# A change to a kernel

A Trainium2 kernel in raw Bass. Each change is traced through the code before it is run; then its result is given, and at the end why.

## The inputs

From the reference program:

~~~python
kernel_name = 'mk_flamingo_gated_d1_seqx_r4_1289a8'
~~~

The reference program's inputs, by name, type and shape:

~~~text
x: float32 [32, 128, 256]
ctx_1024: float32 [32, 128, 256]
g_xattn: float32 [1]
g_ffn: float32 [1]
L0_xattn_w: float32 [1, 1, 256]
L0_xattn_u: float32 [1, 1, 256]
L0_ffn_clip_x: float32 [1]
L0_ffn_clip_down: float32 [1]
L0_ffn_w_gate: float32 [704, 256]
L0_ffn_w_up: float32 [704, 256]
L0_ffn_w_down: float32 [256, 704]
~~~

## The kernel

This version passes the check below. Parts that the changes do not touch are left out, as marked.

~~~python
from contextlib import ExitStack
import concourse.bass as bass
from concourse import mybir
ALU = mybir.AluOpType
ACT = mybir.ActivationFunctionType
AX = mybir.AxisListType
F32 = mybir.dt.float32
BF16 = mybir.dt.bfloat16
I8 = mybir.dt.int8
P = 128
QMAX = 127.0
EPS = 1e-5
def wait(engine, semaphore, value):
    if isinstance(value, int) and value <= 0:
        return
    engine.wait_ge(semaphore, value)
def gated_rwkv_ffn(nc, x, ctx_kv, g_xattn, g_ffn, w, u, clip_x, clip_down, w_gate, w_up, w_down, out):
    SEQS, T, C = x.shape
    I = w_gate.shape[0]
    CH = C // P
    GS = 4
    GROUPS = SEQS // GS
    UNIT = GS * T
    GC = GS * C
    TOK = SEQS * T
    KI = I // P
    IR = I - KI * P
    KA = KI + 1
    BT = 1024
    BLOCKS = TOK // BT
    HB = KI * BT + BT // 2
    CK = 8
    CHUNKS = C // CK
    PAIRS = CHUNKS // 2
    CG = C // P
    LAGS = 2 * T - 1
    SLOTS = 6
    BANKS = 6
    HALF = CK * SEQS
    assert T == P and IR == P // 2 and UNIT == 512 and CH == 2 and 2 * HALF == 512 and CG == 2
    with ExitStack() as stack:
        def sb(name, shape, dt=F32):
            return stack.enter_context(nc.sbuf_tensor(name, shape, dt))
        def sem(name):
# ... lines 45 to 51 stand in the diff
        w_scale = sb("w_scale", [P, 2, KA])
        ident = sb("ident", [P, P])
        ident_b = sb("ident_b", [P, P], BF16)
# ... lines 55 to 67 stand in the diff
        w_intb = sb("w_intb", [P, WC], BF16)
        ekp = hidden[:, 0:2 * SEQS * C]
        ek, pk = [ekp.rearrange("p (c q b) -> p q c b", q=2, b=SEQS)[:, q, :, :] for q in range(2)]
        at = 2 * SEQS * C
        ring = [hidden[:, at + i * GC:at + (i + 1) * GC] for i in range(SLOTS)]
# ... lines 73 to 92 stand in the diff
        silu_even = [silu_out[:, 0, :], h8_space[:, 0:BT]]
        up_even = [up_out[:, :], h8_space[:, BT:2 * BT]]
# ... lines 95 to 102 stand in the diff
            before = 0 if b == 0 else KA + 2 * (b - 1)
            return before + (k + 1 if b == 0 else 1 + k // (KA // 2))
        EVEN = (KA + 1) // 2
        ODD = KA // 2
        SUMS = TOK // (2 * T)
        dve_sums = [n for n in range(SUMS) if n >= SUMS - 8 and n % 4 >= 2]
        pool_sums = [n for n in range(SUMS) if n not in dve_sums]
        def turned(g):
            return ps[:, 2 * (g % 3):2 * (g % 3) + 2, :].rearrange("p a n -> p (a n)")
        def group(tile, g):
            return tile[:, :, g * GS:(g + 1) * GS]
        names = ["g_x", "g_f", "clx", "cld", "tanh_x", "tanh_f", "sgx", "sgd", "s_x", "inv_x", "s_h", "inv_h",
                 "top", "out_scale"]
        S = {n: small[:, i:i + 1] for i, n in enumerate(names)}
# ... lines 117 to 119 left out
        top_all = small[:, 28:29]
        w_inv = sb("w_inv", [P, 2, KA])
        down_diag = sb("down_diag", [P, CH, P])
        mix_scale = sb("mix_scale", [P, 2, KA])
        bn1 = sb("bn1", [P, GS, 6])
        mv1 = sb("mv1", [P, SEQS, 2])
        ve1 = sb("ve1", [P, GS])
# ... lines 127 to 138 stand in the diff
            "ones_set", "ident_set", "flip_set", "lags_set", "lag_done", "lag_stored",
            "tanh_done", "clips_done", "prep",
# ... lines 141 to 149 stand in the diff
        ring_in = [sem(f"ring_in{i}") for i in range(SLOTS)]
        weights_in = s["gate_in"], s["up_in"], s["down_in"]
        block = stack.enter_context(nc.Block())
        x_v = x.rearrange("b t c -> t b c")
        ctx_v = ctx_kv.rearrange("b t c -> t b c")
# ... lines 155 to 162 stand in the diff
                sp.dma_start(S[name], src.rearrange("(a b) -> a b", a=1).broadcast_to([P, 1])) \
                    .then_inc(s[name + "_in"], 16)
            def load_ctx(g):
                if g >= SLOTS:
                    sp.wait_ge(s["ctx_back"], g - SLOTS + 1)
                sp.dma_start(ring[g % SLOTS].rearrange("p (b c) -> p b c", c=C),
                             ctx_v[:, g * GS:(g + 1) * GS, :]).then_inc(ring_in[g % SLOTS], 16)
            def load_x(g):
                sp.dma_start(seqs(x_all, g * GS, GS), x_v[:, g * GS:(g + 1) * GS, :]).then_inc(x_in[g], 16)
            def load_lags(j):
# ... lines 173 to 175 left out
                else:
                    sp.wait_ge(s["ab_done"], before - GROUPS + 1)
                src = bass.AP(lag_dram, j * CK * LAGS, [[1, P], [LAGS, CK], [1, T]])
                sp.dma_start(lag_tile(j), src).then_inc(ring_in[(GROUPS + j) % SLOTS], 16)
# ... lines 180 to 222 left out
        def _(pool):
# ... lines 224 to 228 left out
            for i, value in enumerate((-0.5, EPS, -1.0)):
                nc.gpsimd.memset(consts[:, i, :], value).then_inc(s["ones_set"], 1)
# ... lines 231 to 234 left out
            nc.gpsimd.tensor_copy(ident_b[:, :], ident[:, :]).then_inc(s["ident_set"], 1)
# ... lines 236 to 238 left out
            def rstd1(g):
                pool.wait_ge(s["mv1_done"], g + 1)
                mean, var = mv1[:, g * GS:(g + 1) * GS, 0], mv1[:, g * GS:(g + 1) * GS, 1]
                nr, mr = nr1[:, g * GS:(g + 1) * GS], mr1[:, g * GS:(g + 1) * GS]
                nc.gpsimd.tensor_tensor(ve1[:, :], var, consts[:, 1, :], ALU.add).then_inc(s["ve1_done"], 1)
                pool.wait_ge(s["ve1_done"], g + 1)
                nc.gpsimd.tensor_tensor(rs1[:, :], ve1[:, :], consts[:, 0, :], ALU.pow).then_inc(s["rs1_done"], 1)
# ... lines 246 to 289 stand in the diff
                nc.gpsimd.tensor_tensor(xs, xs, ffn[n // 4 % 2][:, n % 4, :], ALU.add).then_inc(s["sum_done"], 1)
        @block.scalar
        def _(act):
            act.wait_ge(s["g_x_in"], 16)
            nc.scalar.activation(S["tanh_x"], S["g_x"], ACT.Tanh).then_inc(s["tanh_done"], 1)
            nc.scalar.preload_act_table_set("natural_log_exp_and_others")
            def lag_weights():
# ... lines 297 to 303 left out
                nc.scalar.activation(lag_w[:, :, T - 1], wu[:, CG:2 * CG], ACT.Exp).then_inc(s["lag_done"], 1)
                act.wait_ge(s["lag_done"], CG + 1)
                act.dma_start(lag_dram[:, :], lag_w.rearrange("p i j -> p (i j)")).then_inc(s["lag_stored"], 16)
            def exp_k(g):
                act.wait_ge(s["ctx_back"], g + 1)
                nc.scalar.activation(group(ek, g), turned(g).rearrange("p (b c) -> p c b", c=C), ACT.Exp).then_inc(s["ek_done"], 1)
            def exp_z(g):
                if g in DVE_Z:
                    act.wait_ge(s["z1_done"], DVE_Z.index(g) + 1)
                    nc.scalar.activation(ez[:, :, g * GS:(g + 1) * GS],
                                         z1[:, DVE_Z.index(g) % 2, :].rearrange("p (b c) -> p c b", c=C),
                                         ACT.Exp).then_inc(s["ez_done"], 1)
                    return
                act.wait_ge(s["sc1_done"], g + 1)
                xs = seqs(x_all[:, :], g * GS, GS)
                for i in range(GS):
                    n = g * GS + i
# ... lines 321 to 345 stand in the diff
                for i in range(parts):
                    last = nc.scalar.activation(w_int[:, i * cols:(i + 1) * cols], w_nat[m][:, i * cols:(i + 1) * cols],
                                                ACT.Copy, scale=inverse[:, i:i + 1])
                last.then_inc(s["w_quant"], 1)
            def cast_weights(m):
                act.wait_ge(s["w_quant"], m + 1)
                wait(act, s["w_turned"], m)
                nc.scalar.activation(w_intb[:, :], w_int[:, :], ACT.Copy).then_inc(s["w_cast"], 1)
            def keep_weights(m):
                act.wait_ge(s["w_turned"], m + 1)
                banks = ps[:, TURN:TURN + 2, 0:KA * P // 2].bitcast(BF16)
                dst = (wgT[:, :, :], wuT[:, :, :], wdT[:, :, :].rearrange("p k (h n) -> p h k n", n=P))[m]
                if m == 2:
                    banks = banks.rearrange("p h (k n) -> p h k n", n=P)
                nc.scalar.activation(dst, banks, ACT.Copy).then_inc(s["w_stored"], 1)
            def exp_clips():
                act.wait_ge(s["clx_in"], 16)
                nc.scalar.activation(S["sgx"], S["clx"], ACT.Exp, scale=-1.0).then_inc(s["clips_done"], 1)
                act.wait_ge(s["cld_in"], 16)
                nc.scalar.activation(S["sgd"], S["cld"], ACT.Exp, scale=-1.0).then_inc(s["clips_done"], 1)
            def tanh_ffn():
                nc.scalar.preload_act_table(ACT.Silu)
                act.wait_ge(s["g_f_in"], 16)
                nc.scalar.activation(S["tanh_f"], S["g_f"], ACT.Tanh).then_inc(s["tanh_done"], 1)
            lag_weights()
            AHEAD = 5
            for g in range(GROUPS + AHEAD):
                if g < GROUPS:
                    exp_z(g)
# ... lines 375 to 381 stand in the diff
                    cast_weights(0)
                if m == 8:
                    keep_weights(0)
                    quantise_weights(1)
                    cast_weights(1)
                if m == 11:
                    keep_weights(1)
                    quantise_weights(2)
                    cast_weights(2)
                if m == 14:
# ... lines 392 to 413 stand in the diff
                    act.wait_ge(s["gate_done"], KA * b + k + 1)
                    if b == 0 and k == 0:
                        act.wait_ge(s["scale_x"], 1)
                    even = EVEN * b + k // 2
                    if k % 2 == 0:
                        wait(act, s["h_even"], even - 1)
                    else:
                        wait(act, s["h_odd"], ODD * (b + 1) + k // 2)
                    nc.scalar.activation(silu_out[:, 1, 0:cols] if k % 2 else silu_even[even % 2], banks[0],
                                         ACT.Silu, scale=mix_scale[:, 0, k:k + 1]).then_inc(s["silu_done"], 1)
                    if k % 2 == 0:
# ... lines 425 to 430 stand in the diff
                    if k == 0:
                        wait(act, s["down_done"], 4 * (b - 1))
                    cols = slice(k * BT, min(end * BT, HB))
                    nc.scalar.activation(hq[:, b % 2, cols], h8[:, b % 2, cols], ACT.Copy).then_inc(s["hq_done"], 1)
        @block.vector
        def _(dve):
            prep = [0]
            def link(ins):
                prep[0] += 1
                ins.then_inc(s["prep"], 1)
                dve.wait_ge(s["prep"], prep[0])
            def product(g):
                dve.wait_ge(s["ek_done"], g + 1)
                nc.vector.tensor_tensor(group(pk, g), group(ek, g), turned(g).rearrange("p (b c) -> p c b", c=C),
                                        ALU.mult).then_inc(s["pk_done"], 1)
            def weight_scales(m):
                dve.wait_ge(weights_in[m], 48 if m < 2 else 32)
                rows = w_nat[m].rearrange("p (k c) -> p k c", c=C if m < 2 else KA * P)
                scale, inverse = (w_scale[:, m, :], w_inv[:, m, :]) if m < 2 else (down_scale, down_inv)
                link(nc.vector.tensor_reduce(scale, rows, AX.X, ALU.max, apply_absolute_value=True))
                link(nc.vector.tensor_scalar(scale, scale, 1.0 / QMAX, None, ALU.mult))
                nc.vector.reciprocal(inverse, scale).then_inc(s["w_rec"], 1)
            def stats1(g):
                dve.wait_ge(x_in[g], 16)
                wait(dve, s["mv1_done"], g)
                xs = seqs(x_all[:, :], g * GS, GS)
                for i in range(GS):
                    last = nc.vector.bn_stats(bn1[:, i, :], xs[:, i, :])
                last.then_inc(s["bn1_done"], 1)
                dve.wait_ge(s["bn1_done"], g + 1)
                for i in range(GS):
                    last = nc.vector.bn_aggr(mv1[:, g * GS + i, :], bn1[:, i, :])
                last.then_inc(s["mv1_done"], 1)
            def normalise1(g):
                i = DVE_Z.index(g)
                dve.wait_ge(s["sc1_done"], g + 1)
                wait(dve, s["ez_done"], DVE_Z[i - 2] + 1 if i >= 2 else 0)
                for k in range(GS):
                    n = g * GS + k
# ... lines 470 to 513 stand in the diff
                    link(nc.vector.tensor_scalar(S[n], S[n], 1.0, None, ALU.add))
                    link(nc.vector.reciprocal(S[n], S[n]))
            def down_diagonals():
                for h in range(CH):
                    link(nc.vector.tensor_scalar(down_diag[:, h, :], ident[:, :], down_scale[:, h:h + 1], None,
                                                 ALU.mult))
            for g in range(GROUPS):
                stats1(g)
                if g - 1 in DVE_Z:
# ... lines 523 to 539 stand in the diff
                    weight_scales(1)
                if m == 9:
# ... lines 542 to 560 stand in the diff
                dve.wait_ge(s[prefix + "T"], 1)
# ... lines 562 to 576 stand in the diff
                cols = BT if k < KI else BT // 2
                dve.wait_ge(s["silu_done"], KA * b + k + 3)
                dve.wait_ge(s["up_done"], KA * b + k + 1)
                nc.vector.scalar_tensor_tensor(
                    hidden[:, bass.ds(b * HB + k * BT, cols)],
                    ps[:, 6:8, :].rearrange("p a n -> p (a n)")[:, 0:cols],
                    mix_scale[:, 1, k:k + 1], silu_out[:, 1, 0:cols], ALU.mult, ALU.mult).then_inc(s["h_odd"], 1)
            def peak(b, k):
                cols = BT if k < KI else BT // 2
                if k % 2:
                    dve.wait_ge(s["h_odd"], ODD * (b + 1) + k // 2 + 1)
                else:
# ... lines 589 to 599 stand in the diff
                peak(b, 1)
                multiply(b, 3)
                peak(b, 3)
# ... lines 603 to 612 stand in the diff
            def quantise_h(b):
                for k, end in pieces(b):
                    if k == 0:
                        wait(dve, s["hq_done"], piece(b - 2, KA - 1) if b >= 2 else 0)
                    last = min(end * BT, HB)
                    nc.vector.tensor_scalar(h8[:, b % 2, k * BT:last], hidden[:, b * HB + k * BT:b * HB + last],
                                            S["inv_h"], None, ALU.mult).then_inc(s["h8_done"], 1)
            quantise_h(0)
            dve.wait_ge(s["tanh_done"], 2)
            link(nc.vector.tensor_tensor(S["out_scale"], S["s_h"], S["tanh_f"], ALU.mult))
# ... lines 623 to 626 left out
            for b in range(BLOCKS):
                if b + 2 < BLOCKS:
                    quantise_h(b + 2)
                for i in range(4):
# ... lines 631 to 633 left out
                    nc.vector.tensor_tensor(ffn[b % 2][:, i, :].rearrange("p (j c) -> p j c", c=C),
                                            ps[:, 4 * (b % 2) + i, :].rearrange("p (j c) -> p j c", c=C),
                                            down_row[:, :, :], ALU.mult).then_inc(s["ffn_done"], 1)
                for n in [n for n in dve_sums if n // 4 == b]:
                    dve.wait_ge(s["ffn_done"], n + 1)
                    xs = x_all[:, n * 2 * C:(n + 1) * 2 * C]
                    nc.vector.tensor_tensor(xs, xs, ffn[b % 2][:, n % 4, :], ALU.add).then_inc(s["dve_sum_done"], 1)
        @block.tensor
        def _(pe):
            def reverse(g):
                pe.wait_ge(ring_in[g % SLOTS], 16 * (g // SLOTS + 1))
                wait(pe, s["pk_done"], g - 2)
                for i in range(2):
                    half = slice(i * GC // 2, (i + 1) * GC // 2)
                    last = nc.tensor.matmul(turned(g)[:, half], flip[:, :], ring[g % SLOTS][:, half], start=True, stop=True)
                last.then_inc(s["ctx_back"], 1)
            def accumulate(j):
                n = GROUPS + j
# ... lines 652 to 658 stand in the diff
                                            ekp[:, (j * CK + c) * 2 * SEQS:(j * CK + end) * 2 * SEQS], start=True, stop=True)
                last.then_inc(s["ab_done"], 1)
            def turn_weights(m):
                pe.wait_ge(s["w_cast"], m + 1)
                wait(pe, s["w_stored"], m)
                for h in range(CH):
                    bank = ps[:, TURN + h, 0:KA * P // 2].bitcast(BF16)
                    for k in range(KA):
# ... lines 667 to 684 stand in the diff
            for j in range(CHUNKS):
# ... lines 686 to 693 stand in the diff
                                    ident[:, :]).then_inc(s[prefix + "T"], 1)
# ... lines 695 to 703 stand in the diff
                        elif k % 2 == 0:
                            pe.wait_ge(s["up_kept"], EVEN * (b + 1) + k // 2)
# ... lines 706 to 725 stand in the diff
                last = nc.tensor.matmul(ps[:, 6, h * P:(h + 1) * P], ones[:, :], down_diag[:, h, :], start=True, stop=True)
            last.then_inc(s["row_ps"], 1)
            def down(b, sl):
                for first, end in pieces(b):
                    pe.wait_ge(s["hq_done"], piece(b, first))
                    for i in range(4):
                        if first == 0:
                            wait(pe, s["ffn_done"], 4 * (b - 2) + i + 1)
                        for k in range(first, end):
                            for j in range(2):
# ... lines 736 to 738 left out
                                else:
                                    rows_ = slice(IR, P) if t * P >= BT // 2 else slice(0, IR)
                                    col = KI * BT + t * P % (BT // 2)
                                    lhs, rhs = hq[rows_, sl, col:col + P], wdT[rows_, KI, :]
                                last = nc.tensor.matmul(ps[:, 4 * sl + i, j * C:(j + 1) * C], lhs, rhs,
# ... lines 744 to 766 left out
~~~

## The check

Each version is built for the chip and then run in the instruction-level simulator with its race detector on. The run must end, and the outputs must be finite and agree with the reference within bounds. A version can fail by a data race, a semaphore race, a deadlock, NaN or inf, wrong values, a read of memory that it has not written, or a refusal by the build. The simulator fills memory that was never written with NaN and refuses most reads of bytes that still belong to an earlier tile. The race detector takes semaphore waits and drains, with what follows from them, as order. Queue order serves between TensorE's matmuls and transposes, except in the row-tile case below; on another engine it does not order a compute instruction's write after an earlier compute instruction's read, whatever the distance. It also counts as data races, when nothing orders them, two engines on one PSUM bank and 32-partition quadrant, reads included; two matmuls from different row tiles of one tiling mode into one bank and quadrant; and two Pool instructions in which different Q7 cores both read or both write the same 16 partitions, the cores being counted from each operand's start partition. A wait on an engine's compute instruction covers its earlier compute instructions. Most reads of SBUF or PSUM bytes last written under another tensor's name are refused, padding included.

## Change 1, to the kernel above

~~~diff
--- before.py
+++ after.py
@@ -45,7 +45,7 @@
             return stack.enter_context(nc.semaphore(name))
         x_all = sb("x_all", [P, SEQS * C])
         z_t = sb("z_t", [P, CH, TOK])
-        xq = sb("xq", [P, 2, 2, CH, 512], BF16)
+        early = sb("early", [P, 4 * UNIT])
         wgT = sb("wgT", [P, CH, KA * P], BF16)
         wuT = sb("wuT", [P, CH, KA * P], BF16)
         wdT = sb("wdT", [P, KA, C], BF16)
@@ -55,13 +55,12 @@
         ones = sb("ones", [P, P])
         flip = sb("flip", [P, P])
         small = sb("small", [P, 64])
-        peaks = sb("peaks", [P, GROUPS])
         h_peaks = sb("h_peaks", [P, BLOCKS * KA])
         down_row = sb("down_row", [P, 2, C])
         silu_out = sb("silu_out", [P, 2, BT])
         up_out = sb("up_out", [P, BT])
         hidden = sb("hidden", [P, BLOCKS * HB])
-        x8 = sb("x8", [P, 2, CH, 512], I8)
+        lows = sb("lows", [P, UNIT])
         h8_space = sb("h8_space", [P, 2 * HB // 4])
         WC = KA * C
         w_int = sb("w_int", [P, WC], I8)
@@ -73,20 +72,23 @@
         assert at + SLOTS * GC <= BLOCKS * HB and CK * T == GC
         def lag_tile(j):
             return ring[(GROUPS + j) % SLOTS].rearrange("p (g t) -> p g t", t=T)
-        z_all = hidden[:, 0:SEQS * C]
         z_flat = z_t[:, :, :].rearrange("p h n -> p (h n)")
         ez = z_flat.rearrange("p (c b) -> p c b", b=SEQS)
         late = silu_out[:, :, :].rearrange("p s n -> p (s n)")
         den = h8_space[:, WC:WC + 2 * 512].rearrange("p (s n) -> p s n", s=2)
         rden = late[:, 0:2 * 512].rearrange("p (s n) -> p s n", s=2)
-        mixed = late[:, 2 * 512:4 * 512].rearrange("p (s c b) -> p s c b", s=2, b=SEQS)
+        num = late[:, 2 * 512:4 * 512].rearrange("p (s n) -> p s n", s=2)
         lnd = up_out[:, 0:512]
         DVE_Z = 0, 2, 4, 6
         z1 = late[:, 0:2 * GC].rearrange("p (s n) -> p s n", s=2)
         lag_w = up_out[:, 512:512 + CG * LAGS].rearrange("p (i j) -> p i j", i=CG)
         lag_row = down_row[:, :, :].rearrange("p j c -> p (j c)")[:, 0:LAGS]
-        xq_flat = xq[:, :, :, :, :].rearrange("p a b c d -> p (a b c d)").bitcast(F32)
-        w_nat = [xq_flat[:, 0:WC], h8_space[:, 0:WC], xq_flat[:, 0:WC]]
+        w_nat = [early[:, 0:WC], h8_space[:, 0:WC], early[:, 0:WC]]
+        highs = early[:, 3 * UNIT:4 * UNIT]
+        q8 = z_flat[:, TOK:TOK + TOK // 2].bitcast(I8)
+        QB = 4
+        qb = [z_flat[:, TOK + TOK // 2 + i * UNIT:TOK + TOK // 2 + (i + 1) * UNIT].bitcast(BF16) for i in range(QB)]
+        qT = z_flat[:, 0:TOK].bitcast(BF16).rearrange("p (h n) -> p h n", h=CH)
         hq = z_flat[:, 0:HB].bitcast(BF16).rearrange("p (s n) -> p s n", s=2)
         ffn = [tile.rearrange("p (s n) -> p s n", s=4) for tile in (z_flat[:, HB:HB + 4 * 512], late)]
         h8 = h8_space[:, :].bitcast(I8).rearrange("p (s n) -> p s n", s=2)
@@ -95,8 +97,16 @@
         lag_dram = nc.dram_tensor("lag_w", [P, CG * LAGS], F32, kind="Internal")
         ps = stack.enter_context(nc.psum_tensor("ps", [P, 8, 512], F32))
         TURN = 6
-        def z_bank(g):
-            return (2, 6, 0)[g % 3]
+        def turned_q(g):
+            return ps[:, 5 + 2 * (g % 2), :].bitcast(BF16).rearrange("p (h n) -> p h n", h=CH)
+        def pair_banks(m, q):
+            first = 2 * m % BANKS
+            banks = ps[:, first:first + 2, :].rearrange("p k n -> p (k n)")
+            return banks.rearrange("p (c q b) -> p q c b", q=2, b=SEQS)[:, q, :, :]
+        def by_sequence(tile, m):
+            return tile[:, m % 2, :].rearrange("p (c b) -> p b c", b=SEQS)
+        def pair_x(m):
+            return x_all[:, :].rearrange("p (b c) -> p b c", c=C)[:, :, 2 * m * CK:2 * (m + 1) * CK]
         def pieces(b):
             return [(k, k + 1) for k in range(KA)] if b == 0 else [(0, KA // 2), (KA // 2, KA)]
         def piece(b, k):
@@ -127,12 +137,15 @@
         rs1 = sb("rs1", [P, GS])
         nr1 = sb("nr1", [P, SEQS])
         mr1 = sb("mr1", [P, SEQS])
-        bn2 = sb("bn2", [P, SEQS, 2, 6])
-        mv2 = sb("mv2", [P, SEQS, 2])
-        ve2 = sb("ve2", [P, GS])
-        rs2 = sb("rs2", [P, SEQS])
-        nr2 = sb("nr2", [P, SEQS])
-        mr2 = sb("mr2", [P, SEQS])
+        PARTS = 3
+        part_pairs = [0, 8, 13, PAIRS]
+        bn2 = sb("bn2", [P, SEQS, 2 * PARTS, 3])
+        early_n = sb("early_n", [P, 4])
+        late_n = sb("late_n", [P, 3])
+        row = {n: sb("row_" + n, [P, SEQS])[:, :] for n in ("mean", "rs", "a", "b")}
+        for i, n in enumerate(("sum", "m2", "ln", "sq", "var", "hi", "lo", "peak")):
+            row[n] = up_out[:, 512 + i * SEQS:512 + (i + 1) * SEQS]
+        wide = up_out[:, 768:1024].rearrange("p (i n) -> p i n", i=2)
         consts = sb("consts", [P, 3, GS])
         s = {n: sem(n) for n in (
             "gate_in", "up_in", "down_in", "g_x_in", "g_f_in", "clx_in", "cld_in", "w_in", "u_in",
@@ -141,9 +154,9 @@
             "w_rec", "w_quant", "w_cast", "w_turned", "w_stored",
             "ctx_back", "ek_done", "pk_done", "ab_done", "den_done", "ln_done", "rden_done", "mix_done", "x1_done",
             "bn1_done", "mv1_done", "ve1_done", "rs1_done", "sc1_done", "z1_done", "ez_done",
-            "bn2_done", "mv2_done", "ve2_done", "rs2_done", "sc2_done", "z_done", "z_last", "zT", "z_kept", "peak_done",
+            "x1_last", "extremes_done", "num_done", "counts_set", "m2_done", "ln2_done", "rs2_done", "q8_done", "qb_done", "qT_done", "q_kept",
             "top_done", "topT",
-            "scale_x", "x8_done", "xq_done", "gate_done", "up_done", "silu_done", "up_kept", "h_even", "h_odd",
+            "scale_x", "gate_done", "up_done", "silu_done", "up_kept", "h_even", "h_odd",
             "hpeak_done", "h_top_done", "h_topT", "row_ps",
             "h8_done", "hq_done", "down_done", "ffn_done", "sum_done", "dve_sum_done", "out_done")}
         x_in = [sem(f"x_in{g}") for g in range(GROUPS)]
@@ -155,8 +168,6 @@
         out_v = out.rearrange("b t c -> t b c")
         def seqs(tile, first, n):
             return tile[:, first * C:(first + n) * C].rearrange("p (b c) -> p b c", c=C)
-        def half_bank(j, q):
-            return ps[:, j % BANKS, :].rearrange("p (c q b) -> p q c b", q=2, b=SEQS)[:, q, :, :]
         @block.sync
         def _(sp):
             def load_values(name, src):
@@ -246,44 +257,34 @@
                 pool.wait_ge(s["rs1_done"], g + 1)
                 nc.gpsimd.tensor_tensor(nr, rs1[:, :], consts[:, 2, :], ALU.mult)
                 nc.gpsimd.tensor_tensor(mr, rs1[:, :], mean, ALU.mult).then_inc(s["sc1_done"], 1)
-            def rstd2(g):
-                pool.wait_ge(s["mv2_done"], g + 1)
-                mean, var = mv2[:, g * GS:(g + 1) * GS, 0], mv2[:, g * GS:(g + 1) * GS, 1]
-                rs, nr, mr = [t[:, g * GS:(g + 1) * GS] for t in (rs2, nr2, mr2)]
-                nc.gpsimd.tensor_tensor(ve2[:, :], var, consts[:, 1, :], ALU.add).then_inc(s["ve2_done"], 1)
-                pool.wait_ge(s["ve2_done"], g + 1)
-                nc.gpsimd.tensor_tensor(rs, ve2[:, :], consts[:, 0, :], ALU.pow).then_inc(s["rs2_done"], 1)
-                pool.wait_ge(s["rs2_done"], 2 * g + 1)
-                nc.gpsimd.tensor_tensor(nr, rs, consts[:, 2, :], ALU.mult).then_inc(s["rs2_done"], 1)
-                pool.wait_ge(s["rs2_done"], 2 * g + 2)
-                nc.gpsimd.tensor_tensor(mr, nr, mean, ALU.mult).then_inc(s["sc2_done"], 1)
+            for i, n in enumerate((8 * CK, 8 * CK, 5 * CK, 5 * CK)):
+                nc.gpsimd.memset(early_n[:, i:i + 1], float(n))
+            for i, n in enumerate((26 * CK, 3 * CK, 3 * CK)):
+                last = nc.gpsimd.memset(late_n[:, i:i + 1], float(n))
+            last.then_inc(s["counts_set"], 1)
             def residual(m):
-                pool.wait_ge(s["mix_done"], 2 * m + 2)
-                xs = x_all[:, :].rearrange("p (b c) -> p b c", c=C)[:, :, 2 * m * CK:2 * (m + 1) * CK]
-                nc.gpsimd.tensor_tensor(xs, xs, mixed[:, m % 2, :, :].rearrange("p c b -> p b c"),
-                                        ALU.add).then_inc(s["x1_done"], 1)
+                pool.wait_ge(s["num_done"], m + 1)
+                pool.wait_ge(s["rden_done"], m + 1)
+                nc.gpsimd.tensor_tensor(num[:, m % 2, :], num[:, m % 2, :], rden[:, m % 2, :], ALU.mult).then_inc(s["mix_done"], 1)
+                pool.wait_ge(s["mix_done"], m + 1)
+                nc.gpsimd.tensor_tensor(pair_x(m), pair_x(m), by_sequence(num, m), ALU.add).then_inc(s["x1_done"], 1)
             for g in range(GROUPS):
                 rstd1(g)
-            for m in range(PAIRS):
+            for m in range(PAIRS - 1):
                 residual(m)
-            def normalise_last(g):
-                n = g * GS + GS - 1
-                pool.wait_ge(s["sc2_done"], g + 1)
-                nc.gpsimd.tensor_scalar(z_all[:, n * C:(n + 1) * C], x_all[:, n * C:(n + 1) * C], rs2[:, n:n + 1],
-                                        mr2[:, n:n + 1], ALU.mult, ALU.add).then_inc(s["z_last"], 1)
-            rstd2(0)
-            for g in range(GROUPS):
-                if g + 1 < GROUPS:
-                    rstd2(g + 1)
-                normalise_last(g)
-            with pool.Fori(0, BLOCKS // 2) as pair:
-                b = 2 * pair
-                for i in range(2 * EVEN):
-                    half, k = i // EVEN, 2 * (i % EVEN)
-                    pool.wait_ge(s["silu_done"], KA * (b + half) + k + 3)
-                    pool.wait_ge(s["up_kept"], EVEN * (b + 1) + i + 1)
-                    nc.gpsimd.tensor_tensor(hidden[:, bass.ds((b + half) * HB + k * BT, BT)], silu_even[i % 2],
-                                            up_even[i % 2], ALU.mult).then_inc(s["h_even"], 1)
+            def cast_q(g):
+                pool.wait_ge(s["q8_done"], g + 1)
+                wait(pool, s["qT_done"], g - QB + 1)
+                nc.gpsimd.tensor_copy(qb[g % QB], q8[:, g * GC:(g + 1) * GC]).then_inc(s["qb_done"], 1)
+            for b in range(BLOCKS):
+                for i in range(EVEN):
+                    k, even = 2 * i, EVEN * b + i
+                    pool.wait_ge(s["silu_done"], KA * b + k + 3)
+                    pool.wait_ge(s["up_kept"], even + EVEN + 1)
+                    nc.gpsimd.tensor_tensor(hidden[:, b * HB + k * BT:b * HB + (k + 1) * BT], silu_even[even % 2],
+                                            up_even[even % 2], ALU.mult).then_inc(s["h_even"], 1)
+                    if i < 2 and b + 1 < BLOCKS:
+                        cast_q(2 * (b + 1) + i)
             for n in pool_sums:
                 pool.wait_ge(s["ffn_done"], n + 1)
                 xs = x_all[:, n * 2 * C:(n + 1) * 2 * C]
@@ -321,25 +322,30 @@
                     last = nc.scalar.activation(ez[:, :, n], xs[:, i, :], ACT.Exp,
                                                 scale=nr1[:, n:n + 1], bias=mr1[:, n:n + 1])
                 last.then_inc(s["ez_done"], 1)
+            def numerator(m):
+                act.wait_ge(s["ab_done"], 2 * m + 2)
+                wait(act, s["x1_done"], m - 1)
+                nc.scalar.activation(num[:, m % 2, :].rearrange("p (c b) -> p c b", b=SEQS), pair_banks(m, 1), ACT.Copy,
+                                     scale=S["tanh_x"]).then_inc(s["num_done"], 1)
             def reciprocal(m):
-                act.wait_ge(s["den_done"], 2 * m + 2)
+                act.wait_ge(s["den_done"], m + 1)
                 wait(act, s["rden_done"], m)
                 nc.scalar.activation(lnd, den[:, m % 2, :], ACT.Ln).then_inc(s["ln_done"], 1)
                 act.wait_ge(s["ln_done"], m + 1)
-                wait(act, s["mix_done"], 2 * m - 2)
+                wait(act, s["mix_done"], m - 1)
                 nc.scalar.activation(rden[:, m % 2, :], lnd, ACT.Exp, scale=-1.0).then_inc(s["rden_done"], 1)
-            def normalise(g):
-                act.wait_ge(s["sc2_done"], g + 1)
-                xs = seqs(x_all[:, :], g * GS, GS)
-                for i in range(GS - 1):
-                    n = g * GS + i
-                    last = nc.scalar.activation(z_all[:, n * C:(n + 1) * C], xs[:, i, :], ACT.Identity,
-                                                scale=rs2[:, n:n + 1], bias=mr2[:, n:n + 1])
-                last.then_inc(s["z_done"], 1)
-            def keep_z(g):
-                act.wait_ge(s["zT"], g + 1)
-                nc.scalar.activation(z_t[:, :, g * UNIT:(g + 1) * UNIT], ps[:, z_bank(g):z_bank(g) + 2, :],
-                                     ACT.Copy).then_inc(s["z_kept"], 1)
+            def rstd2():
+                act.wait_ge(s["m2_done"], 1)
+                nc.scalar.activation(row["ln"], row["m2"], ACT.Ln, bias=consts[:, 1, 0:1],
+                                     scale=1.0 / C).then_inc(s["ln2_done"], 1)
+                act.wait_ge(s["ln2_done"], 1)
+                nc.scalar.activation(row["rs"], row["ln"], ACT.Exp, scale=-0.5).then_inc(s["rs2_done"], 1)
+            def cast_first(g):
+                act.wait_ge(s["q8_done"], g + 1)
+                nc.scalar.activation(qb[g % QB], q8[:, g * GC:(g + 1) * GC], ACT.Copy).then_inc(s["qb_done"], 1)
+            def keep_q(g):
+                act.wait_ge(s["qT_done"], g + 1)
+                nc.scalar.activation(qT[:, :, g * UNIT:(g + 1) * UNIT], turned_q(g), ACT.Copy).then_inc(s["q_kept"], 1)
             def quantise_weights(m):
                 act.wait_ge(s["w_rec"], m + 1)
                 cols, parts, inverse = (C, KA, w_inv[:, m, :]) if m < 2 else (KA * P, CH, down_inv)
@@ -375,7 +381,9 @@
                 if g >= AHEAD:
                     exp_k(g - AHEAD)
             act.wait_ge(s["lag_stored"], 16)
+            act.wait_ge(s["tanh_done"], 1)
             for m in range(PAIRS):
+                numerator(m)
                 reciprocal(m)
                 if m == 4:
                     quantise_weights(0)
@@ -392,22 +400,14 @@
                     keep_weights(2)
                 if m == 12:
                     exp_clips()
+            rstd2()
             tanh_ffn()
-            normalise(0)
-            for g in range(1, GROUPS):
-                normalise(g)
-                keep_z(g - 1)
-            def cast_x(b, sl):
-                for j in range(2):
-                    act.wait_ge(s["x8_done"], 2 * b + j + 1)
-                    wait(act, s["up_done"], KA * (b - 1))
-                    nc.scalar.activation(xq[:, sl, j, :, :], x8[:, j, :, :], ACT.Copy).then_inc(s["xq_done"], 1)
-            keep_z(GROUPS - 1)
-            cast_x(0, 0)
+            cast_first(0)
+            cast_first(1)
+            keep_q(0)
+            keep_q(1)
             for b in range(BLOCKS):
                 for k in range(KA):
-                    if k == 2 and b + 1 < BLOCKS:
-                        cast_x(b + 1, (b + 1) % 2)
                     cols = BT if k < KI else BT // 2
                     banks = [ps[:, 4 * (k % 2) + 2 * m:4 * (k % 2) + 2 * m + 2, :].rearrange("p a n -> p (a n)")[:, 0:cols]
                              for m in range(2)]
@@ -425,6 +425,9 @@
                         act.wait_ge(s["up_done"], KA * b + k + 1)
                         nc.scalar.activation(up_even[even % 2], banks[1], ACT.Copy,
                                              scale=mix_scale[:, 1, k:k + 1]).then_inc(s["up_kept"], 1)
+                    if k == 4 and b + 1 < BLOCKS:
+                        keep_q(2 * b + 2)
+                        keep_q(2 * b + 3)
             for b in range(BLOCKS):
                 for k, end in pieces(b):
                     act.wait_ge(s["h8_done"], piece(b, k))
@@ -470,44 +473,49 @@
                     last = nc.vector.tensor_scalar(z1[:, i % 2, k * C:(k + 1) * C], x_all[:, n * C:(n + 1) * C],
                                                    nr1[:, n:n + 1], mr1[:, n:n + 1], ALU.mult, ALU.add)
                 last.then_inc(s["z1_done"], 1)
-            def stats2(n, h):
-                return nc.vector.bn_stats(bn2[:, n, h, :], x_all[:, n * C + h * P:n * C + (h + 1) * P])
-            def early_stats(first, n):
-                dve.wait_ge(s["x1_done"], PAIRS // 2)
+            def stats2(part, first, n):
+                begin, end = part_pairs[part:part + 2]
+                at_, cols = begin * 2 * CK, (end - begin) * 2 * CK
+                dve.wait_ge(s["x1_done"], min(end, PAIRS - 1))
                 for i in range(first, first + n):
-                    stats2(i, 0)
-            def late_stats(g):
-                dve.wait_ge(s["x1_done"], PAIRS)
-                for i in range(GS):
-                    last = stats2(g * GS + i, 1)
-                last.then_inc(s["bn2_done"], 1)
-                dve.wait_ge(s["bn2_done"], g + 1)
-                for i in range(GS):
-                    last = nc.vector.bn_aggr(mv2[:, g * GS + i, :], bn2[:, g * GS + i, :, :].rearrange("p h n -> p (h n)"))
-                last.then_inc(s["mv2_done"], 1)
-            def denominator(j):
-                dve.wait_ge(s["ab_done"], j + 1)
-                if j == 0:
+                    last = nc.vector.bn_stats(bn2[:, i, 2 * part:2 * part + 2, :].rearrange("p s f -> p (s f)"),
+                                              x_all[:, i * C + at_:i * C + at_ + cols])
+                return last
+            def merge(first, n, counts, mean, m2):
+                means, squares = bn2[:, :, first:first + n, 1], bn2[:, :, first:first + n, 2]
+                many = counts[:, 0:n].rearrange("p (o s) -> p o s", o=1).broadcast_to([P, SEQS, n])
+                wa, wb = [wide[:, i, 0:SEQS * n].rearrange("p (b s) -> p b s", s=n) for i in range(2)]
+                link(nc.vector.tensor_tensor(wa, means, many, ALU.mult))
+                link(nc.vector.tensor_reduce(row["sum"], wa, AX.X, ALU.add))
+                total = {4: 26 * CK, 3: C}[n]
+                link(nc.vector.tensor_scalar(mean, row["sum"], 1.0 / total, None, ALU.mult))
+                around = mean.rearrange("p (b o) -> p b o", o=1).broadcast_to([P, SEQS, n])
+                link(nc.vector.tensor_tensor(wa, means, around, ALU.subtract))
+                link(nc.vector.tensor_tensor(wb, wa, wa, ALU.mult))
+                link(nc.vector.tensor_tensor(wb, wb, many, ALU.mult))
+                link(nc.vector.tensor_tensor(wb, wb, squares, ALU.add))
+                return nc.vector.tensor_reduce(m2, wb, AX.X, ALU.add)
+            def denominator(m):
+                dve.wait_ge(s["ab_done"], 2 * m + 2)
+                if m == 0:
                     dve.wait_ge(s["ez_done"], GROUPS)
-                m, i = j // 2, j % 2
-                if i == 0:
-                    wait(dve, s["ln_done"], m - 1)
-                nc.vector.scalar_tensor_tensor(den[:, m % 2, i * HALF:(i + 1) * HALF].rearrange("p (c b) -> p c b", b=SEQS),
-                                               ez[:, j * CK:(j + 1) * CK, :], 1.0, half_bank(j, 0),
+                wait(dve, s["ln_done"], m - 1)
+                nc.vector.scalar_tensor_tensor(den[:, m % 2, :].rearrange("p (c b) -> p c b", b=SEQS),
+                                               ez[:, 2 * m * CK:2 * (m + 1) * CK, :], 1.0, pair_banks(m, 0),
                                                ALU.add, ALU.mult).then_inc(s["den_done"], 1)
-            def mix(j):
-                m, i = j // 2, j % 2
+            def residual_last():
+                m = PAIRS - 1
+                dve.wait_ge(s["num_done"], m + 1)
                 dve.wait_ge(s["rden_done"], m + 1)
-                if i == 0:
-                    wait(dve, s["x1_done"], m - 1)
-                nc.vector.scalar_tensor_tensor(mixed[:, m % 2, i * CK:(i + 1) * CK, :], half_bank(j, 1), S["tanh_x"],
-                                               rden[:, m % 2, i * HALF:(i + 1) * HALF].rearrange("p (c b) -> p c b", b=SEQS),
-                                               ALU.mult, ALU.mult).then_inc(s["mix_done"], 1)
-            def peak_z(g):
-                dve.wait_ge(s["z_done"], g + 1)
-                dve.wait_ge(s["z_last"], g + 1)
-                nc.vector.tensor_reduce(peaks[:, g:g + 1], z_all[:, g * GC:(g + 1) * GC], AX.X, ALU.max,
-                                        apply_absolute_value=True).then_inc(s["peak_done"], 1)
+                link(nc.vector.tensor_tensor(num[:, m % 2, :], num[:, m % 2, :], rden[:, m % 2, :], ALU.mult))
+                nc.vector.tensor_tensor(pair_x(m), pair_x(m), by_sequence(num, m), ALU.add).then_inc(s["x1_last"], 1)
+                dve.wait_ge(s["x1_last"], 1)
+            def extremes(m):
+                dve.wait_ge(s["x1_done"], min(m + 1, PAIRS - 1))
+                wait(dve, s["extremes_done"], 2 * m - 2)
+                for tile, op in ((highs, ALU.max), (lows[:, :], ALU.min)):
+                    run = tile.rearrange("p (b c) -> p b c", b=SEQS)
+                    nc.vector.tensor_tensor(run, pair_x(0) if m == 1 else run, pair_x(m), op).then_inc(s["extremes_done"], 1)
             def sigmoid_clips():
                 dve.wait_ge(s["clips_done"], 2)
                 for n in ("sgx", "sgd"):
@@ -523,17 +531,10 @@
                     normalise1(g - 1)
             for g in range(GROUPS):
                 product(g)
-            dve.wait_ge(s["tanh_done"], 1)
-            denominator(0)
-            denominator(1)
-            done = 0
             for m in range(PAIRS):
-                if m + 1 < PAIRS:
-                    denominator(2 * m + 2)
-                mix(2 * m)
-                if m + 1 < PAIRS:
-                    denominator(2 * m + 3)
-                mix(2 * m + 1)
+                denominator(m)
+                if m >= 3:
+                    extremes(m - 2)
                 if m == 3:
                     weight_scales(0)
                 if m == 6:
@@ -542,19 +543,37 @@
                     weight_scales(2)
                     dve.wait_ge(s["ident_set"], 2)
                     down_diagonals()
-                if m == 13:
+                if m == 7:
                     sigmoid_clips()
-                if m > 9:
-                    n = min(6, SEQS - done)
-                    early_stats(done, n)
-                    done += n
-            assert done == SEQS
-            for g in range(GROUPS):
-                if g >= 3:
-                    peak_z(g - 3)
-                late_stats(g)
-            for g in range(GROUPS - 3, GROUPS):
-                peak_z(g)
+                if 10 <= m < 14:
+                    stats2(0, 8 * (m - 10), 8)
+                if m == 14:
+                    stats2(1, 0, 8)
+            extremes(PAIRS - 2)
+            link(stats2(1, 8, SEQS - 8))
+            dve.wait_ge(s["counts_set"], 1)
+            dve.wait_ge(s["lag_stored"], 16)
+            link(merge(0, 4, early_n, row["mean"], row["m2"]))
+            link(nc.vector.tensor_copy(bn2[:, :, 3, 1], row["mean"]))
+            link(nc.vector.tensor_copy(bn2[:, :, 3, 2], row["m2"]))
+            residual_last()
+            link(stats2(2, 0, SEQS))
+            merge(3, 3, late_n, row["mean"], row["m2"]).then_inc(s["m2_done"], 1)
+            mean, rs, sq, var = [row[n] for n in ("mean", "rs", "sq", "var")]
+            extremes(PAIRS - 1)
+            dve.wait_ge(s["extremes_done"], 2 * (PAIRS - 1))
+            nc.vector.tensor_reduce(row["hi"], highs.rearrange("p (b c) -> p b c", b=SEQS), AX.X, ALU.max)
+            link(nc.vector.tensor_reduce(row["lo"], lows[:, :].rearrange("p (b c) -> p b c", b=SEQS), AX.X, ALU.min))
+            dve.wait_ge(s["m2_done"], 1)
+            nc.vector.tensor_tensor(row["hi"], row["hi"], mean, ALU.subtract)
+            nc.vector.tensor_tensor(row["lo"], mean, row["lo"], ALU.subtract)
+            link(nc.vector.tensor_scalar(var, row["m2"], 1.0 / C, EPS, ALU.mult, ALU.add))
+            nc.vector.tensor_tensor(row["peak"], row["hi"], row["lo"], ALU.max)
+            dve.wait_ge(s["rs2_done"], 1)
+            link(nc.vector.tensor_tensor(sq, rs, rs, ALU.mult))
+            link(nc.vector.scalar_tensor_tensor(sq, sq, -0.5, var, ALU.mult, ALU.mult))
+            link(nc.vector.scalar_tensor_tensor(rs, sq, 1.5, rs, ALU.add, ALU.mult))
+            link(nc.vector.tensor_tensor(row["peak"], row["peak"], rs, ALU.mult))
             def global_peak(tile, prefix, quotient, scale, inverse):
                 nc.vector.tensor_reduce(S["top"], tile, AX.X, ALU.max,
                                         apply_absolute_value=True).then_inc(s[prefix + "_done"], 1)
@@ -562,15 +581,18 @@
                 link(nc.vector.tensor_reduce(top_all, ps[:, 4, 0:P], AX.X, ALU.max))
                 link(nc.vector.tensor_scalar(scale, top_all, quotient, 1.0 / QMAX, ALU.mult, ALU.mult))
                 link(nc.vector.reciprocal(inverse, scale))
-            dve.wait_ge(s["peak_done"], GROUPS)
-            global_peak(peaks[:, :], "top", S["sgx"], S["s_x"], S["inv_x"])
+            global_peak(row["peak"], "top", S["sgx"], S["s_x"], S["inv_x"])
             nc.vector.sem_inc(s["h_odd"], ODD)
-            def quantise_x(b):
-                dve.wait_ge(s["z_kept"], 2 * b + 2)
-                for j in range(2):
-                    nc.vector.tensor_scalar(x8[:, j, :, :], z_t[:, :, bass.ds(b * BT + j * 512, 512)], S["inv_x"], None,
-                                            ALU.mult).then_inc(s["x8_done"], 1)
+            def quantise_x(g):
+                for i in range(GS):
+                    n = g * GS + i
+                    last = nc.vector.tensor_scalar(q8[:, n * C:(n + 1) * C], x_all[:, n * C:(n + 1) * C],
+                                                   row["a"][:, n:n + 1], row["b"][:, n:n + 1], ALU.mult, ALU.add)
+                last.then_inc(s["q8_done"], 1)
+            link(nc.vector.tensor_scalar(row["a"], rs, S["inv_x"], None, ALU.mult))
+            link(nc.vector.scalar_tensor_tensor(row["b"], mean, -1.0, row["a"], ALU.mult, ALU.mult))
             quantise_x(0)
+            quantise_x(1)
             nc.vector.tensor_scalar(mix_scale[:, :, :], w_scale[:, :, :], S["s_x"], None, ALU.mult).then_inc(s["scale_x"], 1)
             dve.wait_ge(s["scale_x"], 1)
             def multiply(b, k):
@@ -589,11 +611,10 @@
                     dve.wait_ge(s["h_even"], EVEN * b + k // 2 + 1)
                 nc.vector.tensor_reduce(h_peaks[:, bass.ds(KA * b + k, 1)], hidden[:, bass.ds(b * HB + k * BT, cols)],
                                         AX.X, ALU.max, apply_absolute_value=True).then_inc(s["hpeak_done"], 1)
-            def requantise_x(b):
-                dve.wait_ge(s["xq_done"], 2 * b)
-                quantise_x(b)
             def hidden_block(b, first, last):
-                requantise_x(b + 1) if not last else None
+                if not last:
+                    quantise_x(2 * b + 2)
+                    quantise_x(2 * b + 3)
                 peak(b - 1, 4) if not first else None
                 multiply(b, 1)
                 peak(b, 0)
@@ -603,10 +624,8 @@
                 multiply(b, 5)
                 peak(b, 2)
                 peak(b, 5)
-            hidden_block(0, True, False)
-            with dve.Fori(1, BLOCKS - 1) as b:
-                hidden_block(b, False, False)
-            hidden_block(BLOCKS - 1, False, True)
+            for b in range(BLOCKS):
+                hidden_block(b, b == 0, b == BLOCKS - 1)
             peak(BLOCKS - 1, 4)
             dve.wait_ge(s["hpeak_done"], BLOCKS * KA)
             global_peak(h_peaks[:, :], "h_top", S["sgd"], S["s_h"], S["inv_h"])
@@ -652,7 +671,8 @@
                 pe.wait_ge(ring_in[n % SLOTS], 16 * (n // SLOTS + 1))
                 if j == 0:
                     pe.wait_ge(s["pk_done"], GROUPS)
-                wait(pe, s["mix_done"], j - BANKS + 1)
+                wait(pe, s["den_done"], (j - BANKS) // 2 + 1)
+                wait(pe, s["num_done"], (j - BANKS) // 2 + 1)
                 for c in range(CK):
                     end = min(c + 2, CK)
                     last = nc.tensor.matmul(ps[:, j % BANKS, c * 2 * SEQS:end * 2 * SEQS], lag_tile(j)[:, c, :],
@@ -667,18 +687,14 @@
                         at_ = k * C + h * P if m < 2 else (h * KA + k) * P
                         last = nc.tensor.transpose(bank[:, k * P:(k + 1) * P], w_intb[:, at_:at_ + P], ident_b[:, :])
                 last.then_inc(s["w_turned"], 1)
-            def turn_z(g):
-                pe.wait_ge(s["z_done"], g + 1)
-                pe.wait_ge(s["z_last"], g + 1)
-                if g == 1:
-                    pe.wait_ge(s["w_stored"], 3)
-                wait(pe, s["z_kept"], g - 2)
+            def turn_q(g):
+                pe.wait_ge(s["qb_done"], g + 1)
+                wait(pe, s["q_kept"], g - 1)
                 for h in range(CH):
                     for i in range(GS):
-                        n = g * GS + i
-                        last = nc.tensor.transpose(ps[:, z_bank(g) + h, i * T:(i + 1) * T],
-                                                   z_all[:, n * C + h * P:n * C + (h + 1) * P], ident[:, :])
-                last.then_inc(s["zT"], 1)
+                        last = nc.tensor.transpose(turned_q(g)[:, h, i * T:(i + 1) * T],
+                                                   qb[g % QB][:, i * C + h * P:i * C + (h + 1) * P], ident_b[:, :])
+                last.then_inc(s["qT_done"], 1)
             pe.wait_ge(s["flip_set"], 1)
             for g in range(GROUPS):
                 reverse(g)
@@ -686,8 +702,6 @@
                 accumulate(j)
                 if j in (14, 21, 27):
                     turn_weights((14, 21, 27).index(j))
-            for g in range(GROUPS):
-                turn_z(g)
             def every_partition(prefix):
                 pe.wait_ge(s[prefix + "_done"], 1)
                 nc.tensor.transpose(ps[:, 4, 0:P], S["top"].broadcast_to([P, P]),
@@ -695,9 +709,16 @@
             every_partition("top")
             pe.sem_inc(s["up_kept"], EVEN)
             pe.sem_inc(s["silu_done"], 2)
-            pe.wait_ge(s["z_kept"], GROUPS - 1)
-            def gate_up(b, sl):
+            pe.wait_ge(s["w_stored"], 3)
+            turn_q(0)
+            turn_q(1)
+            def gate_up(b):
                 for k in range(KA):
+                    if k == KI and b + 1 < BLOCKS:
+                        pe.wait_ge(s["silu_done"], KA * b + k + 1)
+                        pe.wait_ge(s["h_odd"], ODD * (b + 1) + k // 2)
+                        turn_q(2 * b + 2)
+                        turn_q(2 * b + 3)
                     for m, wT in ((0, wgT), (1, wuT)):
                         if m == 0:
                             pe.wait_ge(s["silu_done"], KA * b + k + 1)
@@ -706,20 +727,18 @@
                         else:
                             pe.wait_ge(s["h_odd"], ODD * (b + 1) + k // 2)
                         for j in range(2):
-                            if k == 1 and m == 1 and j == 0:
-                                pe.wait_ge(s["z_kept"], GROUPS)
                             if k == 0 and m == 0:
-                                pe.wait_ge(s["xq_done"], 2 * b + j + 1)
+                                pe.wait_ge(s["q_kept"], 2 * b + j + 1)
                             for h in range(CH):
                                 dst = ps[:, 4 * (k % 2) + 2 * m + j, :] if k < KI else \
                                     ps[j * IR:(j + 1) * IR, 4 * (k % 2) + 2 * m, :]
                                 rows_ = P if k < KI else IR
-                                last = nc.tensor.matmul(dst, wT[:, h, k * P:k * P + rows_], xq[:, sl, j, h, :],
+                                last = nc.tensor.matmul(dst, wT[:, h, k * P:k * P + rows_],
+                                                        qT[:, h, b * BT + j * 512:b * BT + (j + 1) * 512],
                                                         start=(h == 0), stop=(h == CH - 1))
                         last.then_inc(s[("gate_done", "up_done")[m]], 1)
-            with pe.Fori(0, BLOCKS, 2) as b:
-                for sl in range(2):
-                    gate_up(b + sl, sl)
+            for b in range(BLOCKS):
+                gate_up(b)
             pe.wait_ge(s["h_odd"], ODD * (BLOCKS + 1))
             every_partition("h_top")
             for h in range(CH):
~~~

### Trace

1. Hunks in order.
- Tensors: `xq`, `x8`, `peaks` go. `early` [P,2048] f32 and `lows` [P,512] come.
- Views: `num` replaces `mixed`. `w_nat[0]`, `w_nat[2]` and `highs` sit in `early`. `q8`, `qb`, `qT` sit in `z_t`.
- Helpers: `turned_q` (banks 5 and 7), `pair_banks`, `by_sequence`, `pair_x`.
- Statistics: `bn2` is reshaped. `early_n`, `late_n`, `row` and `wide` come, the last and most of `row` in `up_out`.
- Semaphores: `num_done`, `x1_last`, `extremes_done`, `counts_set`, `m2_done`, `ln2_done`, `q8_done`, `qb_done`, `qT_done`, `q_kept`.
- Pool: `rstd2` goes, `residual` multiplies and adds, `cast_q` comes, the Fori is unrolled.
- ACT: `numerator`, `rstd2`, `cast_first`, `keep_q` come; `normalise`, `keep_z`, `cast_x` go.
- DVE: `denominator` per pair, `merge`, `residual_last`, `extremes`, `quantise_x` per group; `mix` and `peak_z` go.
- PE: `accumulate` waits on `den_done` and `num_done`; `turn_q` replaces `turn_z`; `gate_up` reads `qT`.

2. Sizes. 2*CK*SEQS = 512 gives SEQS = 32. T = 128, C = 256, GROUPS = 8, CHUNKS = 32, PAIRS = 16, BLOCKS = 4. The peaks for k 0..5 fit KA = 6, KI = 5, so HB = 5632 and WC = 1536.

3. Space, in bytes per partition.
- Large: x_all 32768, z_t 32768, early 8192, three weight tiles 9216, hidden 90112, lows 2048, h8_space 11264, w_int and w_intb 4608, silu_out, up_out and down_row 14336. Sum 205312.
- ident, ones, flip 1536, ident_b 256, small 256, down_diag 1024: 208384.
- bn2 2304, four row tensors 512, counts 28, bn1 96, mv1 256, ve1 and rs1 32, nr1 and mr1 256, consts 48, three scale tiles 144, h_peaks 96: 3772.
- Total 212156 against 224 KiB less 16 KiB of scratch, about 208 KiB. It fits narrowly from the printed tensors, even with 32-byte padding (about 130 more).

4. Views. `q8` is z_flat 4096..6143, 8192 int8 values, equal to SEQS*C. `qb[3]` ends at 6144+2048 = 8192. `qT` is 4096 words, 8192 bf16. `highs` is early 1536..2047, past `w_nat`'s 0..1535. All in bounds and disjoint.

5. PSUM in the chunk phase. `accumulate(j)` fills bank j%6 and increments `ab_done`. For pair m the banks are 2m%6 and the next. Inside them, `(c q b)` interleaves denominator (q=0) and numerator (q=1) columns across both banks. Who reads them?
- DVE: `dve.wait_ge(s["ab_done"], 2 * m + 2)`, then `pair_banks(m, 0)`.
- ACT: `act.wait_ge(s["ab_done"], 2 * m + 2)`, then `pair_banks(m, 1)`.
Before the change both reads, `half_bank(j, 0)` and `half_bank(j, 1)`, were DVE instructions.

6. Does anything order those two reads? Take m = 0. DVE waits `ab_done` 2 and `ez_done` 8, with `ln_done` -1 skipped. ACT waits `lag_stored` 16, `tanh_done` 1 and `ab_done` 2, with `x1_done` -1 skipped. None of these is reached through the other's read: `den_done` 1 is awaited only afterwards, in `reciprocal(0)`, and `num_done` 1 is never awaited by `denominator(0)`. Both may read banks 0 and 1 on all four quadrants at once.

7. A middle trip, m = 5, banks 4 and 5. ACT's `numerator(5)` follows `reciprocal(4)`, which waited `den_done` 5, so it is after denominator(4), not denominator(5). Its `x1_done` 4 covers Pool's residual(3), again earlier work. DVE's denominator(5) waits `ab_done` 12 and `ln_done` 4. The preceding `extremes(2)` waits `x1_done` 3, which leads back to numerator(2). No edge joins the two reads of pair 5. At m = 15 the same holds: `residual_last` waits `num_done` 16, but after the denominator. The Trainium skill's page on PSUM says ScalarE-read with VectorE-read on one bank and quadrant raises PSUM_COLLISION even at disjoint columns. The check counts it too. This is a data race.

8. PE overwriting the banks: `(j - BANKS) // 2 + 1` at j = 6 gives 1 and at j = 8 gives 2, for both semaphores, so pair 0 has been read by both engines before bank 0 is refilled. That side holds.

9. `num` reuse: numerator(2) overwrites num slot 0 after `x1_done` 1, residual(0)'s add. `rden` slot reuse waits `mix_done` m-1, the product that read it. Closed by those two waits.

10. Statistics. Parts cover 128, 80 and 48 columns, with halves 64, 40, 24. early_n is 64,64,40,40, total 208 = 26*8. late_n is 208,24,24, total 256. Slot 3 is overwritten with the merged mean and m2, and `merge(3, 3, ...)` reads 3..5. The counts agree. `up_out` from 512 held `lag_w`; `dve.wait_ge(s["lag_stored"], 16)` precedes the first write.

11. The Newton step: `hi` and `lo` subtractions are followed by a `link` on `var`, whose wait covers them before `peak`. The link on `sq` covers `peak`. `rs` is rewritten after `rs2_done`, and its formula rs*(1.5-0.5*var*rs²) is right.

12. `turn_q` banks. The first two groups use 5 and 7, after `topT`'s bank 4 and after `w_stored` 3. gate_up(0) k=0 waits `q_kept` 1 and 2, so k=1 writes 4..7 only after both copies. At k=5, `silu_done` 6b+6 (two are preloaded) covers silu of k=3, and `h_odd` 3(b+1)+2 covers multiply 3. k=5 itself writes banks 4 and 6, apart from keep_q's 5 and 7. No conflict here.

13. Could the block loop hang? For b=0, DVE sets `q8_done` 4 at the block's start. Pool casts group 2 after even item k=0 and group 3 after k=2, both of which precede k=5 on PE. ACT reaches keep_q(2) after silu 4, whose matmuls precede turn_q(2). Nothing circular. ACT's `qb_done` increments 1 and 2 come before Pool's, since Pool's first cast follows k=0 of gate_up.

14. `hq` over qT and q8 waits on `h8_done`, which follows `h_topT` and all hidden products. The reads are finished.

15. Weighing. Space, statistics, tile lifetimes and the later PSUM phase hold. The unordered ACT and DVE reads of the same pair's banks occur on the first pair and on every later one, woken by the same `ab_done` value. The forecast is a PSUM bank race between `numerator(m)` and `denominator(m)`, first at m = 0.

Verdict before the run: it fails with a data race (chance of passing: 8 in 100).

### Result

The version failed with a data race.

~~~text
PsumBankConflict: PSUM bank conflict (core 0): DVE READ(ps) and the earlier Activation READ(ps) both use PSUM bank 0, partitions 0-31, and nothing orders them: the earlier instruction is Activation instruction #34 and engine DVE is only synchronized with Activation instructions through #33.
Prior Instruction I-472 : ACT Activation wait:S[ab_done]>=2 out=[dt.float32@silu_out_set+1024:[[2048, 128], [1, 512]]] in=[dt.float32@ps_set+32:[[4096, 128], [64, 16], [1, 32]], 0, dt.float32@small_set+4:[[64, 128], [1, 1]], 0] func=ActivationFunctionType.Copy  update:S[num_done]++1
Current Instruction I-922 : DVE TensorScalarPtr wait:S[ez_done]>=8 out=[dt.float32@h8_space_set+1536:[[2816, 128], [1, 512]]] in=[dt.float32@z_t_set:[[8192, 128], [1, 512]], 1, dt.float32@ps_set:[[4096, 128], [64, 16], [1, 32]]] op0=AluOpType.add reverse0=False op1=AluOpType.mult reverse1=False apply_transpose=False is_tensor_scalar_addr=False is_scalar_tensor_tensor=True is_tensor_tensor_scan=False negate_second_output=False  update:S[den_done]++1
~~~

## Trying a fix

Steps 6 and 7: I-472 is `numerator(0)`, I-922 `denominator(0)`, both on bank 0. ACT must await `den_done` m+1. Separately, `if m == 7:` makes DVE await `clips_done` 2, given at ACT's m = 12, beyond `reciprocal(8)`, which needs `den_done` 9: a deadlock, so 13 returns.

~~~diff
--- before.py
+++ after.py
@@ -325,4 +325,5 @@
             def numerator(m):
                 act.wait_ge(s["ab_done"], 2 * m + 2)
+                act.wait_ge(s["den_done"], m + 1)
                 wait(act, s["x1_done"], m - 1)
                 nc.scalar.activation(num[:, m % 2, :].rearrange("p (c b) -> p c b", b=SEQS), pair_banks(m, 1), ACT.Copy,
@@ -544,5 +545,5 @@
                     dve.wait_ge(s["ident_set"], 2)
                     down_diagonals()
-                if m == 7:
+                if m == 13:
                     sigmoid_clips()
                 if 10 <= m < 14:
~~~

Each bank pair is now read by DVE and then by ACT. `denominator(m)` never needs `numerator(m)`, so no cycle arises. Through `ez_done` 8 the new wait also orders numerator(0)'s write to `late` after the reads of `z1`. At m = 13 DVE has already given `den_done` 13, enough for ACT to reach `exp_clips`. No space is added. The remaining risk is a further fault in the statistics or block loop that the early stop hid. Chance of passing: 80 in 100.

The patched version passed the check.

The pass confirms that the two edits together suffice in the simulator; the patched version was not run on a chip. The `den_done` wait cures the race and gives up letting the two engines read one pair together. It also makes the `ab_done` wait in `numerator` redundant. No run tested the m = 13 hunk alone. It gives up the earlier `sigmoid_clips()`; calling `exp_clips()` at ACT's m = 6 might have kept m = 7, by the printed counts of `den_done`. That was not run, and it rests on the left-out SP lines that load the clip values.

## Why change 1 failed

The check counts reads by two engines on one PSUM bank and quadrant. The PSUM page agrees: ScalarE-read with VectorE-read raises `PSUM_COLLISION`, at disjoint columns too, and readers mostly get wrong data, so an overlap would harm a chip run. Before the change, both reads were DVE instructions.

The second fault's rule: a wait deadlocks when the increment it needs lies behind a wait that only a later instruction of the blocked engine can satisfy.

The trace in hindsight. The forecast was right. Step 6 decided it, and the message names its pair. Recounted, one claim is false: step 15 has the unordered reads on every later pair, and step 7 says the same of m = 15, but DVE stops in `sigmoid_clips()` at m = 7 and never issues `denominator(8)`, so they can occur only for pairs 0 to 7. The trace left a gap: step 13 tests only the block loop for a hang, so the stop between `sigmoid_clips()` at m = 7 and `exp_clips()` at m = 12 in the pair loops was never examined. The patched version does not have it. The race at m = 0 comes earlier, so the outcome stands.

To carry over. When a PSUM read moves from one engine to another, check that a wait orders it against the remaining reader of the same bank and 32-partition quadrant, even at disjoint columns. When a call moves to an earlier loop trip, compare its wait with the trip on which the other engine makes the increment.
